# A change to a kernel

A Trainium2 kernel in raw Bass. Each change is traced through the code before it is run; then its result is given, and at the end why.

## The inputs

From the reference program:

~~~python
kernel_name = 'mk_cond_seq_d4_seqx_r4_331e31'
~~~

The reference program's inputs, by name, type and shape:

~~~text
x: float32 [16, 256, 256]
cond_1024: float32 [16, 256]
mask_BxS_bk0: bool [16, 256]
L0_cond_W_mod: float32 [256, 1536]
L0_cond_b_mod: float32 [1536]
L0_cond_W_qkv: float32 [256, 3072]
L0_cond_W_out: float32 [1024, 256]
L0_cond_b_out: float32 [256]
L0_cond_W1: float32 [256, 1024]
L0_cond_b1: float32 [1024]
L0_cond_W2: float32 [1024, 256]
L0_cond_b2: float32 [256]
L1_cond_norm1_w: float32 [256]
L1_cond_film1_w: float32 [256, 512]
L1_cond_film1_b: float32 [512]
L1_cond_q_w: float32 [256, 256]
L1_cond_q_b: float32 [256]
L1_cond_k_w: float32 [256, 256]
L1_cond_k_b: float32 [256]
L1_cond_v_w: float32 [256, 256]
L1_cond_v_b: float32 [256]
L1_cond_proj_w: float32 [256, 256]
L1_cond_proj_b: float32 [256]
L1_cond_norm2_w: float32 [256]
L1_cond_film2_w: float32 [256, 512]
L1_cond_film2_b: float32 [512]
L1_cond_mlp_w1: float32 [256, 1024]
L1_cond_mlp_b1: float32 [1024]
L1_cond_mlp_w2: float32 [1024, 256]
L1_cond_mlp_b2: float32 [256]
L2_cond_qkv_w: float32 [256, 768]
L2_cond_proj_w: float32 [256, 256]
L2_cond_proj_b: float32 [256]
L2_cond_fc1_w: float32 [256, 1024]
L2_cond_fc1_b: float32 [1024]
L2_cond_fc2_w: float32 [1024, 256]
L2_cond_fc2_b: float32 [256]
L2_cond_ada1_w: float32 [256, 256]
L2_cond_ada1_b: float32 [256]
L2_cond_ada2_w: float32 [256, 1536]
L2_cond_ada2_b: float32 [1536]
L3_cond_W_ada: float32 [256, 256]
L3_cond_b_ada: float32 [256]
L3_cond_ln1_g: float32 [256]
L3_cond_ln1_b: float32 [256]
L3_cond_Wqkv: float32 [3072, 256]
L3_cond_qn_g: float32 [64]
L3_cond_qn_b: float32 [64]
L3_cond_kn_g: float32 [64]
L3_cond_kn_b: float32 [64]
L3_cond_Wout: float32 [256, 1024]
L3_cond_mlp_g: float32 [256]
L3_cond_mlp_b: float32 [256]
L3_cond_Wgate: float32 [8, 256]
L3_cond_fc1s: float32 [8, 1024, 256]
L3_cond_b1s: float32 [8, 1024]
L3_cond_fc2s: float32 [8, 256, 1024]
L3_cond_b2s: float32 [8, 256]
~~~

## The kernel

This version passes the check below. Parts that the changes do not touch are left out, as marked.

~~~python
import math
from contextlib import ExitStack, contextmanager
import numpy as np
import concourse.bass as bass
from concourse import mybir
F32 = mybir.dt.float32
F32R = mybir.dt.float32r
U8 = mybir.dt.uint8
U32 = mybir.dt.uint32
I32 = mybir.dt.int32
ALU = mybir.AluOpType
ACT = mybir.ActivationFunctionType
AX = mybir.AxisListType
P = 128
B, N, D = 16, 256, 256
TT = N // P
# ... lines 17 to 42 left out
def semaphores(nc, g, prefix):
    ctx, made = ExitStack(), []
    def sem(name):
        made.append(ctx.enter_context(nc.semaphore(f"{prefix}_{name}")))
        return made[-1]
# ... lines 48 to 53 left out
def conditioning(nc, t, g):
    with semaphores(nc, g, "c") as sem, ExitStack() as ctx:
        sb = lambda n, s, d=F32: ctx.enter_context(nc.sbuf_tensor(f"c_{n}", s, d))
        pb = lambda n: ctx.enter_context(nc.psum_tensor(f"c_{n}_ps", [P, 512], F32))
# ... lines 58 to 62 left out
        rows_b, raw = sb("rows", [B, NROW]), sb("raw", [B, 1536])
# ... lines 64 to 199 left out
        at, raw = slice(1024 * k, 1024 * k + 1024), stage[:, k % slots, :]
        pieces.append((t[nm + "_w1"][k * P:(k + 1) * P, :], raw, raw, home[0][:, at], home[1][:, at]))
    for n in range(2):
        at, raw = slice(1024 * n, 1024 * n + 1024), stage[:, (KD + n) % slots, :]
# ... lines 204 to 269 left out
        tiles = self.g["x"][:, bass.ds(i * n, n), :]
        nc.vector.tensor_tensor(tiles, y[:, 0:n, :], tiles, ALU.add).then_inc(s["done"], 1)
def head256(nc, t, g, nm):
    with semaphores(nc, g, nm) as sem, ExitStack() as ctx:
        sb = lambda n, s, d=F32: ctx.enter_context(nc.sbuf_tensor(f"{nm}_{n}", s, d))
        pb = lambda n: ctx.enter_context(nc.psum_tensor(f"{nm}_{n}_ps", [P, 512], F32))
        qk_ps, v_ps, s_ps = [pb("qk0"), pb("qk1")], pb("v"), [pb("s0"), pb("s1")]
# ... lines 277 to 285 left out
        sq, ve, rstd = sb("sq", [P, TT]), sb("ve", [P, TT]), sb("rstd", [P, TT])
# ... lines 287 to 291 left out
        mx, nmx, total, share = sb("mx", [P, TT]), sb("nmx", [P, TT]), sb("total", [P, TT]), sb("share", [P, TT])
        prob, prob_t = sb("prob", [P, TT, N]), sb("prob_t", [P, TT, N])
        o = [sb(f"o{j}", [P, KD, N], F32R) for j in range(2)]
        scale = D ** -0.5
# ... lines 296 to 300 left out
        stats_done, aggr_done, sq_done, ve_done, rstd_done, xn_done, x_biased = (
            sem(n) for n in ("stats", "aggr", "sq", "ve", "rstd", "xn", "x_biased"))
        tp_done, xm_done, xhi_done, xlo_done = sem("tp"), sem("xm"), sem("xhi"), sem("xlo")
        qk_done, qkhi_done, qklo_done, v_done, v_taken = sem("qk"), sem("qkhi"), sem("qklo"), sem("v_done"), sem("v_taken")
        s_done, mx_done, nmx_done, p_done, share_done = sem("s_done"), sem("mx_done"), sem("nmx_done"), sem("p"), sem("share_done")
# ... lines 306 to 320 left out
            def gated_wait(s, val):
                pool.wait_ge(s, val)
                pool.sem_inc(passed, 1)
# ... lines 324 to 341 left out
        def _(act):
            A = nc.scalar.activation
# ... lines 344 to 348 left out
            def qk_hi(j, c):
# ... lines 350 to 391 left out
        def _(pe):
# ... lines 393 to 429 left out
            def scores(j, first):
                pe.wait_ge(qklo_done, KD * j + KD)
                if not first:
                    pe.wait_ge(p_done, TT * j)
                for qt in range(TT):
                    for c in range(KD):
                        last = three(s_ps[qt][:, 0:N], [x[:, c, qt * P:(qt + 1) * P] for x in q],
                                     [x[:, c, :] for x in k_], c == 0, c == KD - 1)
                    last.then_inc(s_done, 1)
# ... lines 439 to 500 left out
        def _(dve):
# ... lines 502 to 594 left out
            for c in range(KD):
                b = COL_AT["L1_cond_v_b"] + c
                V.tensor_scalar(v_diag[:, c, :], g["ident"][:], cols[:, b:b + 1], None, ALU.mult).then_inc(diag_done, 1)
            modulate(0, True)
            x_low(0)
            for n in range(4):
                dve.wait_ge(whi_done, n + 1)
                V.tensor_tensor(w_lo[:, n, :], raw[:, n, :], w_hi[:, n, :].bitcast(F32), ALU.subtract).then_inc(wlo_done, 1)
# ... lines 603 to 621 left out
def heads64_ahead(nc, t, g, sem):
    g["ahead"] = ExitStack()
    sb = lambda n, s, d=F32: g["ahead"].enter_context(nc.sbuf_tensor(n, s, d))
# ... lines 625 to 629 left out
    for half in range(2):
# ... lines 631 to 639 left out
    def scalar_share(act, m):
        if m:
            act.wait_ge(centred, m)
            nc.scalar.activation(pieces[m - 1][2], pieces[m - 1][1], ACT.Copy).then_inc(w_hi, 1)
        if m == MC:
            act.wait_ge(w_hi, MC)
    def vector_share(dve, m):
        V = nc.vector
        if m < MC:
            src = pieces[m][1]
            heads = src.rearrange("p (h d) -> p h d", d=64)
            dve.wait_ge(landed[m], 16)
            V.tensor_reduce(means[:, m, :], heads, AX.X, ALU.add).then_inc(summed, 1)
            dve.wait_ge(summed, m + 1)
            V.scalar_tensor_tensor(heads, means[:, m, :].unsqueeze(2).to_broadcast([P, 8, 64]), -1.0 / 64, heads,
                                   ALU.mult, ALU.add).then_inc(centred, 1)
        if m:
            dve.wait_ge(w_hi, m)
            V.tensor_tensor(pieces[m - 1][3], pieces[m - 1][1], pieces[m - 1][2].bitcast(F32), ALU.subtract).then_inc(w_lo, 1)
# ... lines 659 to 662 left out
def heads64(nc, t, g, nm):
    qknorm, gated = nm == "L3a", nm == "L0a"
    U, VP, PAIRS, EPS = 8, 4, 4, 1e-5
    cols = g["cols"]
    col = lambda n: cols[:, COL_AT[n]:COL_AT[n] + 1]
    with semaphores(nc, g, nm) as sem, ExitStack() as ctx:
        sb = lambda n, s, d=F32: ctx.enter_context(nc.sbuf_tensor(f"{nm}_{n}", s, d))
        pb = lambda n: ctx.enter_context(nc.psum_tensor(f"{nm}_{n}", [P, 512], F32))
        st_ps = [[pb(f"st{j}{h}") for h in range(2)] for j in range(2)]
        s_ps = [pb("s0"), pb("s1")]
        o_ps, sum_ps = pb("o"), pb("sum")
# ... lines 674 to 679 stand in the diff
            wv, wo = home_chunks(g["home"], 0), home_rows(g["home"], 2)
        else:
# ... lines 682 to 688 left out
        qk_hi, qk_lo = sb("qk_hi", [P, U, 512], F32R), sb("qk_lo", [P, U, 512], F32R)
        v = sb("v", [P, TT, 1024])
        mx, shift = sb("mx", [P, 2, 2, TT]), sb("shift", [P, 4, 2, TT, 64], F32R)
        prob = sb("prob", [P, 4, 2, 512])
# ... lines 693 to 695 left out
        o_hi, o_lo, o32 = sb("o_hi", [P, 2, 512], F32R), sb("o_lo", [P, 2, 512], F32R), sb("o32", [P, 2, 512])
        xm, xn = prob[:, 2, 0, :].rearrange("p (k n) -> p k n", n=N), prob[:, 2, 1, :].rearrange("p (t d) -> p t d", d=D)
        if qknorm:
            raw = g["raw"]
            o_raw = raw[:, PAIRS:U, :]
            sq = prob[:, 0:2, :, :].rearrange("p s h n -> p (s h) n")
# ... lines 702 to 708 stand in the diff
            gate, y = sb("gate", [P, 2, D]), sb("y", [P, TT, D])
            weights = home_weights(nc, t, g, "L0m", sb("w_stage", [P, 2, 1024])[:])
        landed, v_landed, o_landed = ([sem(f"{x}{n}") for n in range(size)] for x, size in (("landed", 8), ("vland", 2), ("oland", 2)))
        hi_done, lo_done, pre, made, spread_in, spread_done = (sem(x) for x in (
            "hi_done", "lo_done", "pre", "made", "spread_in", "spread_done"))
        wv_hi, wv_done, wo_hi, wo_done, rows_made = (sem(x) for x in ("wv_hi", "wv_done", "wo_hi", "wo_done", "rows_made"))
        stats_done, aggr_done, ve_done, rstd_done, xn_done = (sem(x) for x in ("stats", "aggr", "ve", "rstd", "xn"))
        ln_done, xm_done, xhi_done, xlo_done = sem("ln"), sem("xm"), sem("xhi"), sem("xlo")
        qk_done, qkhi_done, qklo_done, vps_done, v_done = (sem(x) for x in ("qk", "qkhi", "qklo", "vps", "v"))
        s_done, mx_done, shift_done, half_done, st_done, p_done = (sem(x) for x in ("s", "mx", "shift", "half", "st", "p"))
        pv_done, sums_done, o_done = sem("pv"), sem("sums"), sem("o")
        rsum_done, rsum_hi_done, both_done, halves_done = sem("rsum"), sem("rsum_hi"), sem("both"), sem("halves")
        over_done, on_done, ohi_done, olo_done = sem("over"), sem("on"), sem("ohi"), sem("olo")
        out_done, taken, gate_in, xh_done, ep_done = (sem(x) for x in ("out", "taken", "gate_in", "xh", "ep"))
        passed, passed_dve = sem("passed"), sem("passed_dve")
        if qknorm:
# ... lines 725 to 731 stand in the diff
                for k in range(KD):
                    at = slice(512 * half, 512 * half + 512)
# ... lines 734 to 743 stand in the diff
                sp.dma_start(dst, src).then_inc(landed[n], 16)
            for k in range(KD):
                sp.dma_start(v_stage[k], t[nm + "_wv"][k * P:(k + 1) * P, :]).then_inc(v_landed[k], 16)
            if gated:
# ... lines 748 to 751 left out
            heads = t["spread_" + nm][0:2 * U, :]
            by_sum = heads.rearrange("(r q) n -> q r n", q=4)
            for q in range(4):
                for low in range(2):
# ... lines 756 to 766 stand in the diff
                else:
                    sp.wait_ge(wv_done, 2)
                sp.dma_start(o_stage.rearrange("p (c n) -> p c n", n=D),
                             t[nm + "_wo"][4 * n * P:4 * (n + 1) * P, :].rearrange("(c p) n -> p c n", p=P)).then_inc(o_landed[n], 16)
            if gated:
# ... lines 772 to 783 left out
            if qknorm:
                sp.wait_ge(qklo_done, U * B)
# ... lines 786 to 789 left out
        def _(pool):
            def gated_wait(s, val):
                pool.wait_ge(s, val)
                pool.sem_inc(passed, 1)
# ... lines 794 to 810 left out
            for k in range(KD):
                gated_wait(wv_hi, k + 1)
                nc.gpsimd.tensor_tensor(wv[1][:, k, :], v_stage[k], wv[0][:, k, :].bitcast(F32), ALU.subtract).then_inc(wv_done, 1)
            def output_weights():
                for n in range(2):
                    src, cs = o_stage.rearrange("p (c n) -> p c n", n=D), slice(4 * n, 4 * n + 4)
                    gated_wait(o_landed[n], 16)
                    nc.gpsimd.tensor_copy(wo[0][:, cs, :], src).then_inc(wo_hi, 1)
                    gated_wait(wo_hi, n + 1)
                    nc.gpsimd.tensor_tensor(wo[1][:, cs, :], src, wo[0][:, cs, :].bitcast(F32), ALU.subtract).then_inc(wo_done, 1)
# ... lines 821 to 828 stand in the diff
                    nc.gpsimd.tensor_tensor(shift[:, u % 4, :, :, :], neg64[:].unsqueeze(1).unsqueeze(1).to_broadcast([P, 2, TT, 64]),
                                            mx[:, u % 2, :, :].unsqueeze(3).to_broadcast([P, 2, TT, 64]), ALU.mult).then_inc(shift_done, 1)
                def body(i):
# ... lines 832 to 834 left out
                    shift_of(i, 6)
                    shift_of(i, 7)
# ... lines 837 to 844 stand in the diff
                body(B - 1)
            else:
                def body(i):
                    for p in range(3):
# ... lines 849 to 856 stand in the diff
                body(B - 1)
        @block.scalar
        def _(act):
            A = nc.scalar.activation
            def x_hi(i):
                act.wait_ge(xm_done, i + 1)
                A(xt[0][:], xm, ACT.Copy).then_inc(xhi_done, 1)
            def row_high(j):
                act.wait_ge(rsum_done, j + 1)
                A(rsum_hi[:], rsum[:], ACT.Identity, scale=sign[:]).then_inc(rsum_hi_done, 1)
            def o_high(j, n):
# ... lines 868 to 870 left out
                A(o_hi[:, n % 2, :], o32[:, n % 2, :], ACT.Copy).then_inc(ohi_done, 1)
            def body(i, first, final):
                def qk_high(c):
                    act.wait_ge(qk_done, U * i + c + 1)
                    A(qk_hi[:, c, :], qk_bank(c)[:], ACT.Copy).then_inc(qkhi_done, 1)
                def raw_copy(c):
                    act.wait_ge(qk_done, U * i + c + 1)
                    if c >= PAIRS and not first:
# ... lines 879 to 891 stand in the diff
                        act.wait_ge(wv_done, 2)
                    A(lnv, sum_ps[:], ACT.Ln, bias=eps_col[:], scale=1.0 / 64).then_inc(lnv_done, 1)
# ... lines 894 to 900 stand in the diff
                    A(qk_hi[:, u, N:2 * N], raw[:, u, N:2 * N], ACT.Identity, bias=col("kn_b2")).then_inc(qkhi_done, 1)
                def v_copy(n):
                    tt, c0 = n % 2, 512 * (n // 2)
                    act.wait_ge(vps_done, VP * i + n + 1)
                    A(v[:, tt, c0:c0 + 512], v_bank(n)[:], ACT.Copy).then_inc(v_done, 1)
                def exp(u, h):
                    act.wait_ge(st_done, 2 * (U * i + u) + h + 1)
                    A(prob[:, u % 4, h, :], st_ps[u % 2][h][:], ACT.Exp, scale=64 ** -0.5).then_inc(p_done, 1)
                def output(p):
                    act.wait_ge(pv_done, PAIRS * i + p + 1)
                    if qknorm:
                        act.wait_ge(qklo_done, U * i + PAIRS + p + 1)
                    A(o_raw[:, p, :], o_ps[:], ACT.Copy).then_inc(o_done, 1)
                for c in range(U):
                    if c == 1 and not first:
                        row_high(i - 1)
                    if qknorm and c >= 3 and c < 7 and not first:
                        o_high(i - 1, c - 3)
                    if not qknorm and c >= 4 and not first:
                        o_high(i - 1, c - 4)
                    if qknorm:
# ... lines 922 to 928 left out
                if qknorm:
# ... lines 930 to 937 left out
                    v_copy(0)
                    v_copy(1)
# ... lines 940 to 955 stand in the diff
                        if not final:
                            x_hi(i + 1)
                        if qknorm:
                            qn_high(6)
                            qn_high(7)
                    if gated and final:
                        for n in {0: (0,), 1: (1,), 3: (2, 3)}.get(p, ()):
                            weights[1](act, n)
# ... lines 964 to 970 stand in the diff
            for k in range(KD):
                act.wait_ge(v_landed[k], 16)
                A(wv[0][:, k, :], v_stage[k], ACT.Copy).then_inc(wv_hi, 1)
            act.wait_ge(spread_in, SPREADS)
            ins = A(spread[:], spread32, ACT.Copy)
            if qknorm:
                ins = A(spread_q[:], spread_q32, ACT.Copy)
# ... lines 978 to 988 left out
        def _(pe):
            mm = nc.tensor.matmul
            def three(out, lhs, rhs, start, stop):
                mm(out, lhs[0], rhs[0], start=start, stop=False, skip_group_check=True)
                mm(out, lhs[1], rhs[0], start=False, stop=False, skip_group_check=True)
                return mm(out, lhs[0], rhs[1], start=False, stop=stop, skip_group_check=True)
            def transposes(j):
                pe.wait_ge(xn_done, j + 1)
                for k in range(KD):
                    for tt in range(TT):
                        last = nc.tensor.transpose(sum_ps[:, k * N + tt * P:k * N + (tt + 1) * P],
                                                   xn[:, tt, k * P:(k + 1) * P], g["ident"][:])
                last.then_inc(ln_done, 1)
            def over(j, n):
                bank = s_ps[n % 2]
# ... lines 1004 to 1021 left out
            rows = lambda h: slice(64 * h, 64 * h + 64)
            def body(i, first, final):
                def qk(c, j=i):
                    if gated and first and c == 4:
                        pe.wait_ge(lo_done, 8)
                    if c >= 4:
                        pe.wait_ge(sq_done if qknorm else qklo_done, U * j + ((1, 2, 4, 6)[c - 4] if qknorm else c - 3))
                    for part, w in ((0, wq), (1, wk)):
                        for k in range(KD):
                            last = three(qk_bank(c)[:, part * N:(part + 1) * N],
                                         [w[j][:, k, c * P:(c + 1) * P] for j in range(2)],
# ... lines 1033 to 1050 stand in the diff
                    if n < 2:
                        pe.wait_ge(sq_done if qknorm else qklo_done, U * i + n + (7 if qknorm else 5))
                    elif n == 2 and qknorm:
                        pe.wait_ge(lnv_done, 2 * i + 2)
                    elif n == (3 if qknorm else 2):
                        if not first:
                            pe.wait_ge(taken, i)
                    elif not final:
# ... lines 1059 to 1063 left out
                def qk_scale(u):
                    if first and u == 0:
                        pe.wait_ge(spread_done, 1)
                    if u in (0, 4):
                        pe.wait_ge(rqlo_done, 2 * i + 1 + u // 4)
                    if u == 0:
                        pe.wait_ge(sq_done, U * i + 3)
                    elif u == 1:
                        pe.wait_ge(sq_done, U * i + 5)
                    elif u in (5, 7):
                        pe.wait_ge(v_done, VP * i + (u - 3) // 2)
                    else:
                        pe.wait_ge(qn_done, U * i + {2: 1, 3: 2, 4: 3, 6: 4}[u])
                    mm(scale_bank(u)[:], spread_q[:, u * P:(u + 1) * P], rq[u // 4], start=True, stop=True).then_inc(scale_done, 1)
# ... lines 1078 to 1090 stand in the diff
                def scores_t(u):
                    if u >= 2:
# ... lines 1093 to 1098 stand in the diff
                        pe.wait_ge(qklo_done, U * i + u + 1)
                    for kt in range(TT):
                        ks = slice(N + kt * P, N + (kt + 1) * P)
                        for n, (a, b) in enumerate(((qk_hi, qk_hi), (qk_lo, qk_hi), (qk_hi, qk_lo))):
                            for h in range(2):
                                mm(st_ps[u % 2][h][:, kt * N:(kt + 1) * N], a[rows(h), u, ks], b[rows(h), u, 0:N],
                                   start=(kt == 0 and n == 0), stop=False, skip_group_check=True)
                def subtract(u, h, r):
# ... lines 1107 to 1130 stand in the diff
                    else:
                        pe.wait_ge(o_done, PAIRS * i + p)
                    for u in (2 * p, 2 * p + 1):
                        pe.wait_ge(p_done, 2 * (U * i + u) + 2)
                        for kt in range(TT):
                            for h in range(2):
                                hd = 2 * u + h
                                last = mm(o_ps[rows(h), (u % 2) * N:(u % 2 + 1) * N], v[:, kt, hd * 64:(hd + 1) * 64],
                                          prob[:, u % 4, h, kt * N:(kt + 1) * N], start=(kt == 0), stop=(kt == TT - 1),
                                          skip_group_check=True)
                    last.then_inc(pv_done, 1)
                def sums(p, halved):
                    if halved:
                        pe.wait_ge(halves_done, 3 * i + p + 1)
                    else:
                        pe.wait_ge(p_done, 2 * (U * i + 2 * p) + 4)
                    for kt in range(1 if halved else TT):
                        for odd in range(2):
# ... lines 1149 to 1155 stand in the diff
                def last_over(n):
                    if not first:
# ... lines 1158 to 1169 left out
                if qknorm:
# ... lines 1171 to 1174 left out
                    last_over(1)
                    next_norm()
# ... lines 1177 to 1183 stand in the diff
                    qk(6)
                    qk_scale(0)
                    last_project(1)
# ... lines 1187 to 1197 stand in the diff
                    values(1)
                    scores(1)
# ... lines 1200 to 1203 left out
                else:
# ... lines 1205 to 1214 left out
                        pe.wait_ge(wv_done, 2)
# ... lines 1216 to 1224 stand in the diff
                    values(2)
# ... lines 1226 to 1231 stand in the diff
                    pe.wait_ge(p_done, 2 * (U * i + 6) + 1)
                    qk(0, i + 1)
                sums(3, False)
                column_part(3)
                sums(2, True)
# ... lines 1237 to 1239 left out
            if gated:
# ... lines 1241 to 1243 left out
            pe.wait_ge(wo_done, 2)
# ... lines 1245 to 1254 left out
        def _(dve):
# ... lines 1256 to 1267 left out
            def normalise(j):
                dve.wait_ge(rstd_done, j + 1)
                for tt in range(TT):
                    ins = V.tensor_scalar(xn[:, tt, :], tile(j * TT + tt), mv[:, tt, 0:1], rstd[:, tt:tt + 1],
                                          ALU.subtract, ALU.mult)
                ins.then_inc(xn_done, 1)
            def modulate(j):
                dve.wait_ge(ln_done, j + 1)
                at = MOD_AT[nm]
                for k in range(KD):
                    ins = V.tensor_scalar(xm[:, k, :], sum_ps[:, k * N:(k + 1) * N], column(at + k, j),
                                          column(at + 2 + k, j), ALU.mult, ALU.add)
                ins.then_inc(xm_done, 1)
            def x_low(j):
                dve.wait_ge(xhi_done, j + 1)
                V.tensor_tensor(xt[1][:], xm, xt[0][:].bitcast(F32), ALU.subtract).then_inc(xlo_done, 1)
            def reciprocals(j):
                dve.wait_ge(sums_done, j + 1)
                V.reciprocal(rsum[:], sum_ps[:, 0:N]).then_inc(rsum_done, 1)
# ... lines 1287 to 1289 left out
            def over(j, n):
# ... lines 1291 to 1295 left out
                V.tensor_tensor(o32[:, n % 2, :], o_raw[:, n, :], s_ps[n % 2][:], ALU.mult).then_inc(on_done, 1)
            def o_low(j, n):
                dve.wait_ge(ohi_done, PAIRS * j + n + 1)
                V.tensor_tensor(o_lo[:, n % 2, :], o32[:, n % 2, :], o_hi[:, n % 2, :].bitcast(F32), ALU.subtract).then_inc(olo_done, 1)
            def take(j):
# ... lines 1301 to 1303 left out
                if gated:
# ... lines 1305 to 1313 left out
            def body(i, first, final):
                def qk_low(c):
                    dve.wait_ge(qkhi_done, U * i + c + 1)
                    V.tensor_tensor(qk_lo[:, c, :], qk_bank(c)[:], qk_hi[:, c, :].bitcast(F32), ALU.subtract).then_inc(qklo_done, 1)
                def qk_scaled(u):
                    dve.wait_ge(scale_done, U * i + u + 1)
                    V.tensor_tensor(raw[:, u, :], raw[:, u, :], scale_bank(u)[:], ALU.mult).then_inc(qn_done, 1)
                def qn_low(u):
                    dve.wait_ge(qkhi_done, U * i + u + 1)
                    for part, name in ((0, "qn_b2"), (1, "kn_b2")):
                        at = slice(part * N, part * N + N)
                        ins = V.scalar_tensor_tensor(qk_lo[:, u, at], raw[:, u, at], col(name), qk_hi[:, u, at].bitcast(F32),
                                                     ALU.add, ALU.subtract)
                    ins.then_inc(qklo_done, 1)
                def maxes(u):
                    if u >= 2 or not first:
# ... lines 1330 to 1343 stand in the diff
                def last_o_low(n):
                    if not first:
# ... lines 1346 to 1350 left out
                if not qknorm:
# ... lines 1352 to 1356 left out
                if qknorm:
# ... lines 1358 to 1374 left out
                    maxes(0)
                    rq_low(1)
                    maxes(1)
                    for u in range(4, U):
                        qk_scaled(u)
                else:
# ... lines 1381 to 1391 left out
                    last_o_low(1)
                    qk_low(6)
# ... lines 1394 to 1401 stand in the diff
                        maxes(2 * p + 2)
                    if p == 1 and not final:
# ... lines 1404 to 1406 left out
                    if qknorm and p < 3:
                        qn_low(2 * p + 2)
                    if p + 1 < PAIRS:
                        maxes(2 * p + 3)
                    if qknorm and p < 3:
                        qn_low(2 * p + 3)
                    if p == 1 and gated and not first:
                        add(i - 1)
                    if gated and final:
                        for n in {1: (0,), 2: (1,), 3: (2, 3)}.get(p, ()):
                            weights[2](dve, n)
            if qknorm:
                V.memset(eps_col[:], EPS).then_inc(consts, 1)
# ... lines 1420 to 1425 stand in the diff
            x_low(0)
            def remainder(n):
                dve.wait_ge(hi_done, n + 1)
                V.tensor_tensor(pieces[n][3], pieces[n][1], pieces[n][2].bitcast(F32), ALU.subtract).then_inc(lo_done, 1)
# ... lines 1430 to 1433 left out
            dve.wait_ge(wo_done, 2)
# ... lines 1435 to 1443 left out
            if gated:
                add(B - 1)
def heads16_ahead(nc, t, g, sem):
    nm, U = "L2a", 4
    g["ahead"] = ExitStack()
    sb = lambda n, s, d=F32: g["ahead"].enter_context(nc.sbuf_tensor(n, s, d))
# ... lines 1450 to 1458 left out
    v, mx = sb("L2a_v", [P, TT, 16, 32]), sb("L2a_mx", [P, 2, TT, P], F32R)
# ... lines 1460 to 1480 left out
        for at in (0, 64):
# ... lines 1482 to 1501 left out
        for n, (row, c) in enumerate(((0, 17), (64, 17), (32, 0))):
# ... lines 1503 to 1505 left out
        G.tensor_copy(sum_sel[:, 0:4], g["ident"][:].rearrange("p (h d) -> p h d", d=32)[:, :, 16]).then_inc(made, 1)
        G.tensor_copy(sum_sel[:, 4:32], g["ident"][:, 16:17].to_broadcast([P, 28])).then_inc(made, 1)
        pool.wait_ge(made, 18)
    def scalar_share(act, m):
        A = nc.scalar.activation
# ... lines 1511 to 1521 left out
        V = nc.vector
# ... lines 1523 to 1534 left out
def heads16(nc, t, g):
    nm, U, PIECES, EPS, VW = "L2a", 4, 2, 1e-5, 512
    with semaphores(nc, g, nm) as sem, ExitStack() as ctx:
        sb = lambda n, s, d=F32: ctx.enter_context(nc.sbuf_tensor(f"{nm}_{n}", s, d))
        pb = lambda n: ctx.enter_context(nc.psum_tensor(f"{nm}_{n}", [P, 512], F32))
        st_ps = [[pb(f"st{j}{h}") for h in range(2)] for j in range(2)]
        s_ps = [pb("s0"), pb("s1")]
# ... lines 1542 to 1544 left out
        wq, wk, wv, wo, spread, sum_sel, aug_sel, aug, neg_r, masks, v, mx, y_bias = g["h16"]
# ... lines 1546 to 1548 left out
        qk_hi, qk_lo = sb("qk_hi", [P, U, 512], F32R), sb("qk_lo", [P, U, 512], F32R)
        prob = sb("prob", [P, 4, 512])
        o_raw, o32 = sb("o_raw", [P, PIECES, 512]), sb("o32", [P, PIECES, 512])
# ... lines 1552 to 1557 left out
        qk_done, qkhi_done, qklo_done, vps_done, v_done = (sem(x) for x in ("qk", "qkhi", "qklo", "vps", "v"))
        s_done, mx_done, mxt_done, shift_done, st_done, p_done = (sem(x) for x in ("s", "mx", "mxt", "shift", "st", "p"))
# ... lines 1560 to 1585 left out
            def gated_wait(s, val):
                pool.wait_ge(s, val)
                pool.sem_inc(passed, 1)
# ... lines 1589 to 1628 left out
        def _(act):
            A = nc.scalar.activation
# ... lines 1631 to 1677 left out
        def _(pe):
# ... lines 1679 to 1712 left out
            rows = lambda w, h: slice(64 * (w % 2) + 32 * h, 64 * (w % 2) + 32 * h + 32)
# ... lines 1714 to 1719 left out
            def scores(pair, w):
                c = w // 2 % U
                for qt in range(TT):
                    for h in range(2):
                        last = mm(s_ps[h][:, qt * N:(qt + 1) * N], qk_hi[rows(w, h), c, qt * P:(qt + 1) * P],
                                  qk_hi[rows(w, h), c, N:2 * N], start=True, stop=True)
                        if qt == TT - 1:
                            last.then_inc(s_done, 1)
# ... lines 1728 to 1731 left out
            def body(i, first, final):
                def scores_t(w):
                    for kt in range(TT):
                        ks = slice(N + kt * P, N + (kt + 1) * P)
# ... lines 1736 to 1833 left out
        def _(dve):
# ... lines 1835 to 1869 left out
            def maxes(pair, w):
                for h in range(2):
                    dve.wait_ge(s_done, 2 * pair + h + 1)
                    at = 64 * (w % 2) + 32 * h
                    V.tensor_reduce(mx[:, w // 2 % 2, :, at], s_ps[h][:].rearrange("p (t n) -> p t n", t=TT), AX.X, ALU.max).then_inc(mx_done, 1)
# ... lines 1875 to 1930 left out
def mlp(nc, t, g, nm, norm, eps, ahead=None):
    gated = nm != "L1m"
    late = nm == "L2m"
    with semaphores(nc, g, nm) as sem, ExitStack() as ctx:
        sb = lambda n, s, d=F32: ctx.enter_context(nc.sbuf_tensor(f"{nm}_{n}", s, d))
        pb = lambda n: ctx.enter_context(nc.psum_tensor(f"{nm}_{n}", [P, 512], F32))
# ... lines 1937 to 1980 left out
            def gated_wait(s, val):
                pool.wait_ge(s, val)
                pool.sem_inc(passed, 1)
# ... lines 1984 to 2165 left out
def route(nc, t, g, out, moe):
    with semaphores(nc, g, "r") as sem, ExitStack() as ctx:
        sb = lambda n, s, d=F32: ctx.enter_context(nc.sbuf_tensor(f"r_{n}", s, d))
        pb = lambda n: ctx.enter_context(nc.psum_tensor(f"r_{n}", [P, 512], F32))
# ... lines 2170 to 2177 left out
        same, same_b = sb("same", [P, E]), sb("same_b", [P, HALF, E], BF16)
# ... lines 2179 to 2209 left out
        def _(sp):
# ... lines 2211 to 2214 left out
            rows = t["token_rows"].rearrange("(t p) r -> p t r", p=P)
# ... lines 2216 to 2229 left out
                nc.gpsimd.tensor_copy(shifts[0:LOW, j, LOW * j:LOW * (j + 1)], g["ident"][0:LOW, 0:LOW]).then_inc(shifts_made, 1)
# ... lines 2231 to 2294 left out
                    last = nc.tensor.transpose(back_ps[h][:, tt * P:(tt + 1) * P], lgs[:, h, tt * P:(tt + 1) * P], g["ident"][:])
# ... lines 2296 to 2314 left out
            nc.tensor.transpose(thr_ps[:, 0:P], thr_wide[:].bitcast(F32), g["ident"][:]).then_inc(thr_done, 1)
# ... lines 2316 to 2352 left out
            step(V.tensor_reduce(same[:], g["ident"][:].rearrange("p (t e) -> p e t", e=E), AX.X, ALU.add))
# ... lines 2354 to 2471 left out
def experts(nc, t, g, out, moe):
    nm = "moe"
    with semaphores(nc, g, nm) as sem, ExitStack() as ctx:
        sb = lambda n, s, d=F32: ctx.enter_context(nc.sbuf_tensor(f"{nm}_{n}", s, d))
        pb = lambda n: ctx.enter_context(nc.psum_tensor(f"{nm}_{n}", [P, 512], F32))
# ... lines 2477 to 2514 left out
            def gated_wait(s, val):
                pool.wait_ge(s, val)
                pool.sem_inc(passed, 1)
# ... lines 2518 to 2622 left out
                    last = nc.tensor.transpose(tp_ps[k][:, s * P:(s + 1) * P], xn[:, s, k * P:(k + 1) * P], g["ident"][:])
# ... lines 2624 to 2630 left out
        def _(dve):
# ... lines 2632 to 2658 left out
            def low(e, hi_done, dst, src, done):
# ... lines 2660 to 2723 left out
        sb = lambda n, s, d=F32: ctx.enter_context(nc.sbuf_tensor(n, s, d))
        sem = lambda n: ctx.enter_context(nc.semaphore(n))
        g = {"x": sb("x_sb", [P, TILES, D]), "cols": sb("cols_sb", [P, NCOL]), "mod": sb("mod_sb", [P, NMOD, B + 2]),
             "ident": sb("ident_sb", [P, P]), "ones": sb("ones", [P, P]), "ones_r": sb("ones_r", [P, P], F32R),
# ... lines 2728 to 2732 left out
        g.update(home=[sb(f"home{j}", [P, 2048], F32R) for j in range(4)], home_in=[sem(f"home_in{n}") for n in range(4)],
                 home_hi=sem("home_hi"), home_lo=sem("home_lo"))
# ... lines 2735 to 2821 left out
    for n, heads, width in (("L0a", 16, 64), ("L1a", 1, 256), ("L2a", 16, 32), ("L3a", 16, 64)):
# ... lines 2823 to 2826 left out
def kernel(**inputs):
# ... lines 2828 to 2834 left out
    t["token_rows"] = nc.dram_tensor("token_rows", (B * N, ROW), F32, kind="Internal").ap()
# ... lines 2836 to 2839 left out
~~~

## The check

Each version is built for the chip and then run in the instruction-level simulator with its race detector on. The run must end, and the outputs must be finite and agree with the reference within bounds. A version can fail by a data race, a semaphore race, a deadlock, NaN or inf, wrong values, a read of memory that it has not written, or a refusal by the build. The simulator fills memory that was never written with NaN and refuses most reads of bytes that still belong to an earlier tile. The race detector takes semaphore waits and drains, with what follows from them, as order. Queue order serves between TensorE's matmuls and transposes, except in the row-tile case below; on another engine it does not order a compute instruction's write after an earlier compute instruction's read, whatever the distance. It also counts as data races, when nothing orders them, two engines on one PSUM bank and 32-partition quadrant, reads included; two matmuls from different row tiles of one tiling mode into one bank and quadrant; and two Pool instructions in which different Q7 cores both read or both write the same 16 partitions, the cores being counted from each operand's start partition. A wait on an engine's compute instruction covers its earlier compute instructions. Most reads of SBUF or PSUM bytes last written under another tensor's name are refused, padding included.

## Change 1, to the kernel above

~~~diff
--- before.py
+++ after.py
@@ -674,6 +674,7 @@
         turns = st_ps[0] + st_ps[1]
         v_bank = lambda n: ((turns[3], turns[1]) if qknorm else (turns[0], turns[1]))[n] if n < 2 else ((sum_ps, o_ps) if qknorm else (o_ps, sum_ps))[n - 2]
         qk_bank = lambda c: turns[(c if c < 6 else 2 * c - 5) % 4 if qknorm else c % 4]
+        score_bank = lambda u, h: turns[2 + h] if gated and u == 1 else s_ps[h]
         scale_bank = lambda u: turns[(2, 0, 2, 0, 2, 3, 0, 1)[u]]
         if qknorm:
             wq, wk = g["h64"]
@@ -702,7 +703,8 @@
             lnv, rstdq = prob[:, 3, 0, :], prob[:, 3, 1, :]
             rq = [sb("rq", [P, 512], F32R)[:], shift[:, 2:4, :, :, :].rearrange("p s h t q -> p (s h t q)")]
             spread_q = sb("spread_q", [P, U * P], F32R)
-            eps_col = sb("eps_col", [P, 1])
+            eps_col, var_sel = sb("eps_col", [P, 1]), sb("var_sel", [P, 2, 32])
+            low_half, sign_q = sb("low_half", [P, 1]), sb("sign_q", [P, 1])
         else:
             o_raw = sb("o_raw", [P, PAIRS, 512])[:]
         if gated:
@@ -725,7 +727,7 @@
             consts = sem("consts")
             raw_done, sq_done, var_done, lnv_done, rstdq_done, rqhi_done, rqlo_done = (
                 sem(x) for x in ("raw", "sq", "var", "lnv", "rstdq", "rqhi", "rqlo"))
-            scale_done, qn_done = sem("scale"), sem("qn")
+            scale_done, qn_done, sel_made = sem("scale"), sem("qn"), sem("sel_made")
         pieces = []
         for half in range(2 * gated):
             for j, (name, w) in enumerate((("_wq", wq), ("_wk", wk))):
@@ -734,10 +736,11 @@
                     pieces.append((t[nm + name][k * P:(k + 1) * P, at], v[:, j, 512 * k:512 * k + 512] if half else prob[:, j, k, :],
                                    w[0][:, k, at], w[1][:, k, at]))
         o_stage = o32[:].rearrange("p a n -> p (a n)")
+        half_sums = o32[:].rearrange("p a (h n) -> p a h n", h=2)
         v_stage = [prob[:, 3, :, :].rearrange("p h n -> p (h n)"), o_stage]
         block = ctx.enter_context(nc.Block())
         spread32, spread_q32 = (o_raw[:, 2 * j:2 * j + 2, :].rearrange("p c n -> p (c n)") for j in range(2))
-        SPREADS = 128 + 64 * qknorm
+        SPREADS = 128 + 128 * qknorm
         @block.sync
         def _(sp):
             for n, (src, dst, _, _) in enumerate(pieces):
@@ -756,11 +759,11 @@
                     at_row = 32 * q + PAIRS * low
                     sp.dma_start(spread32[at_row:at_row + PAIRS, :], by_sum[q]).then_inc(spread_in, 16)
             if qknorm:
-                by_var = heads.rearrange("(r e h) n -> e r h n", e=2, h=2)
-                for half in range(2):
-                    for e in range(2):
-                        at = 64 * half + 32 * e
-                        sp.dma_start(spread_q32[at:at + U, :], by_var[e].rearrange("r h n -> r h n")).then_inc(spread_in, 16)
+                by_var = heads.rearrange("(r e h) n -> e r h n", e=4, h=2)
+                for low in range(2):
+                    for e in range(4):
+                        at = 32 * e + 16 * low
+                        sp.dma_start(spread_q32[at:at + 4, :], by_var[e].rearrange("r h n -> r h n")).then_inc(spread_in, 16)
             for n in range(2):
                 if n:
                     sp.wait_ge(wo_done, 1)
@@ -821,8 +824,13 @@
             def halves(i, p):
                 gated_wait(pv_done, PAIRS * i + p + 1)
                 both = prob[:, 2 * p % 4:2 * p % 4 + 2, :, :]
-                nc.gpsimd.tensor_tensor(both[:, :, :, 0:N], both[:, :, :, 0:N], both[:, :, :, N:2 * N], ALU.add).then_inc(halves_done, 1)
+                nc.gpsimd.tensor_tensor(half_sums, both[:, :, :, 0:N], both[:, :, :, N:2 * N], ALU.add).then_inc(halves_done, 1)
             if qknorm:
+                nc.gpsimd.memset(var_sel[:], 0.0).then_inc(sel_made, 1)
+                gated_wait(sel_made, 1)
+                for r in range(2):
+                    for at in (2 * r, 16 + 2 * r):
+                        nc.gpsimd.tensor_copy(var_sel[:, r, at:at + 2], g["pair_sel"][:, 30:32]).then_inc(sel_made, 1)
                 gated_wait(made, 2 + 2 * PAIRS)
                 def shift_of(i, u):
                     gated_wait(mx_done, 2 * (U * i + u) + 2)
@@ -837,8 +845,9 @@
                     halves(i, 1)
                     halves(i, 2)
                 token_rstd(1)
+                output_weights()
+                gated_wait(wo_done, 2)
                 body(0)
-                output_weights()
                 with pool.Fori(1, B - 1) as i:
                     token_rstd(i + 1)
                     body(i)
@@ -849,8 +858,9 @@
                         halves(i, p)
                     tail(i)
                 token_rstd(1)
+                output_weights()
+                gated_wait(wo_done, 2)
                 body(0)
-                output_weights()
                 with pool.Fori(1, B - 1) as i:
                     token_rstd(i + 1)
                     body(i)
@@ -879,13 +889,13 @@
                         act.wait_ge(on_done, PAIRS * (i - 1) + c - PAIRS + 1)
                     A(raw[:, c, 0:N], qk_bank(c)[:, 0:N], ACT.Identity, scale=col("qn_g2"))
                     A(raw[:, c, N:2 * N], qk_bank(c)[:, N:2 * N], ACT.Identity, scale=col("kn_g2")).then_inc(raw_done, 1)
-                    if c >= 4:
-                        act.wait_ge(var_done, (U // 2) * i + (c - 4) // 2 + 1)
+                    if c == 4:
+                        act.wait_ge(var_done, 2 * i + 1)
                     elif c == 0 and not first:
                         act.wait_ge(sums_done, i)
                     A(sq[:, c % 4, :], qk_bank(c)[:], ACT.Square).then_inc(sq_done, 1)
                 def norm_rows(half):
-                    act.wait_ge(var_done, (U // 2) * i + 2 * half + 2)
+                    act.wait_ge(var_done, 2 * i + half + 1)
                     if half:
                         act.wait_ge(rqlo_done, 2 * i + 1)
                     elif first:
@@ -894,7 +904,7 @@
                     act.wait_ge(lnv_done, 2 * i + half + 1)
                     A(rstdq, lnv, ACT.Exp, scale=-0.5).then_inc(rstdq_done, 1)
                     act.wait_ge(rstdq_done, 2 * i + half + 1)
-                    A(rq[half], rstdq, ACT.Copy).then_inc(rqhi_done, 1)
+                    A(rq[half], rstdq, ACT.Identity, scale=sign_q[:]).then_inc(rqhi_done, 1)
                 def qn_high(u):
                     act.wait_ge(qn_done, U * i + u + 1)
                     A(qk_hi[:, u, 0:N], raw[:, u, 0:N], ACT.Identity, bias=col("qn_b2"))
@@ -940,16 +950,19 @@
                 for p in range(PAIRS + 1):
                     if p == 1 and not final:
                         act.wait_ge(xlo_done, i + 2)
+                    if p in (2, 3):
+                        act.wait_ge(halves_done, 3 * i + p - 1)
                     if p < PAIRS:
                         exp(2 * p, 0)
                         exp(2 * p, 1)
                         exp(2 * p + 1, 0)
+                        if p:
+                            exp(2 * p + 1, 1)
                     if p:
                         output(p - 1)
                     else:
                         v_copy(3 if qknorm else 2)
-                    if p < PAIRS:
-                        exp(2 * p + 1, 1)
+                        exp(1, 1)
                     if p == 0:
                         if not qknorm:
                             v_copy(3)
@@ -964,7 +977,7 @@
             if qknorm:
                 nc.scalar.preload_act_table_set("natural_log_exp_and_others")
             x_hi(0)
-            act.wait_ge(rows_made, 2)
+            act.wait_ge(rows_made, 4 if qknorm else 2)
             for n, (_, src, hi, _) in enumerate(pieces):
                 act.wait_ge(landed[n], 16)
                 A(hi, src, ACT.Copy).then_inc(hi_done, 1)
@@ -1033,18 +1046,18 @@
                                          [xt[j][:, k, :] for j in range(2)], k == 0, k == KD - 1)
                     last.then_inc(qk_done, 1)
                 def variances(r):
-                    pe.wait_ge(sq_done, U * i + 2 * r + 2)
+                    pe.wait_ge(sq_done, U * i + 4 * r + 4)
+                    if r == 0 and first:
+                        pe.wait_ge(sel_made, 5)
                     if r == 0 and not final:
                         pe.wait_ge(xm_done, i + 2)
                     elif r == 0:
                         pe.wait_ge(rsum_done, i)
-                    elif r == 2:
+                    else:
                         pe.wait_ge(lnv_done, 2 * i + 1)
-                    for half in range(2):
-                        for e in range(2):
-                            at = 64 * half + 32 * e
-                            last = mm(sum_ps[at:at + 32, :], g["pair_sel"][:, 30 - 2 * r:62 - 2 * r], sq[:, (2 * r + e) % 4, :],
-                                      start=(r == 0), stop=(r == U // 2 - 1), skip_group_check=True)
+                    for e in range(4):
+                        last = mm(sum_ps[32 * e:32 * e + 32, :], var_sel[:, r, :], sq[:, e, :],
+                                  start=(r == 0), stop=(r == 1), skip_group_check=True)
                     last.then_inc(var_done, 1)
                 def values(n):
                     tt, c0 = n % 2, 512 * (n // 2)
@@ -1078,13 +1091,15 @@
                 def scores(u):
                     if qknorm:
                         pe.wait_ge(qkhi_done, U * i + u + 1)
-                    if u:
-                        pe.wait_ge(mx_done, 2 * (U * i + u))
+                    if gated and u == 1:
+                        pe.wait_ge(qklo_done, U * (i + 1))
+                    elif u:
+                        pe.wait_ge(mx_done, 2 * (U * i + u) - 2 * (gated and u == 2))
                     elif not first:
                         pe.wait_ge(on_done, PAIRS * i)
                     for qt in range(TT):
                         for h in range(2):
-                            last = mm(s_ps[h][:, qt * N:(qt + 1) * N], qk_hi[rows(h), u, qt * P:(qt + 1) * P],
+                            last = mm(score_bank(u, h)[:, qt * N:(qt + 1) * N], qk_hi[rows(h), u, qt * P:(qt + 1) * P],
                                       qk_hi[rows(h), u, N:2 * N], start=True, stop=True, skip_group_check=True)
                             if qt == TT - 1:
                                 last.then_inc(s_done, 1)
@@ -1093,6 +1108,8 @@
                         pe.wait_ge(p_done, 2 * (U * i + u) - 2)
                     elif qknorm:
                         pe.wait_ge(qn_done, U * (i + 1))
+                    elif u:
+                        pe.wait_ge(mx_done, 2 * (U * i + u) + 2)
                     else:
                         pe.wait_ge(v_done, VP * i + 2)
                     if qknorm:
@@ -1107,24 +1124,26 @@
                     out = st_ps[u % 2][h][:].rearrange("p (k t q) -> p k t q", k=TT, t=TT)[:, :, :, 64 * r:64 * r + 64]
                     diag = shift[rows(r), u % 4, h, :, :].unsqueeze(1).to_broadcast([64, TT, TT, 64])
                     return mm(out, g["ones_r"][rows(r), :], diag, start=False, stop=(r != h), skip_group_check=True)
+                def same_rows(u):
+                    pe.wait_ge(shift_done, U * i + u + 1)
+                    for h in range(2):
+                        last = subtract(u, h, h)
+                    last.then_inc(half_done, 1)
+                def cross_rows(u):
+                    pe.wait_ge(half_done, U * i + u + 1)
+                    for h in range(2):
+                        subtract(u, h, 1 - h).then_inc(st_done, 1)
                 def row_part(p):
                     if p + 1 < PAIRS:
                         scores(2 * p + 2)
                     scores_t(2 * p)
+                    same_rows(2 * p)
                     scores_t(2 * p + 1)
-                    for u in (2 * p, 2 * p + 1):
-                        pe.wait_ge(shift_done, U * i + u + 1)
-                        for h in range(2):
-                            last = subtract(u, h, h)
-                    last.then_inc(half_done, 1)
+                    same_rows(2 * p + 1)
+                    cross_rows(2 * p)
                     if p + 1 < PAIRS:
                         scores(2 * p + 3)
-                    if p >= 2:
-                        sums(p - 2, True)
-                    pe.wait_ge(half_done, PAIRS * i + p + 1)
-                    for u in (2 * p, 2 * p + 1):
-                        for h in range(2):
-                            subtract(u, h, 1 - h).then_inc(st_done, 1)
+                    cross_rows(2 * p + 1)
                 def column_part(p):
                     if p == 0:
                         pe.wait_ge(v_done, VP * (i + 1))
@@ -1149,7 +1168,7 @@
                             for h in range(2):
                                 at = 64 * odd + 32 * h
                                 last = mm(sum_ps[at:at + 32, 0:N], sum_sel[:, p, :],
-                                          prob[:, (2 * p + odd) % 4, h, kt * N:(kt + 1) * N],
+                                          half_sums[:, odd, h, :] if halved else prob[:, (2 * p + odd) % 4, h, kt * N:(kt + 1) * N],
                                           start=(p == 0), stop=(p == 2), skip_group_check=True)
                     if p == 2:
                         last.then_inc(sums_done, 1)
@@ -1177,7 +1196,6 @@
                     qk(4)
                     last_project(0)
                     variances(0)
-                    variances(1)
                     last_over(2)
                     qk(5)
                     last_over(3)
@@ -1187,11 +1205,10 @@
                     qk_scale(1)
                     qk(7)
                     qk_scale(2)
-                    variances(2)
                     if first:
                         pe.wait_ge(wv_done, 2)
                     values(0)
-                    variances(3)
+                    variances(1)
                     qk_scale(3)
                     scores(0)
                     last_project(2)
@@ -1216,9 +1233,9 @@
                     values(0)
                     last_project(1)
                     scores(0)
+                    scores(1)
                     values(1)
                     last_project(2)
-                    scores(1)
                     last_project(3)
                 row_part(0)
                 if not qknorm:
@@ -1226,6 +1243,8 @@
                 values(3)
                 for p in range(1, PAIRS):
                     row_part(p)
+                    if p >= 2:
+                        sums(p - 2, True)
                     column_part(p - 1)
                 if not final:
                     pe.wait_ge(xlo_done, i + 2)
@@ -1330,14 +1349,14 @@
                         dve.wait_ge(shift_done, U * i + u - 1)
                     for h in range(2):
                         dve.wait_ge(s_done, 2 * (U * i + u) + h + 1)
-                        V.tensor_reduce(mx[:, u % 2, h, :], s_ps[h][:].rearrange("p (t n) -> p t n", t=TT), AX.X, ALU.max).then_inc(mx_done, 1)
+                        V.tensor_reduce(mx[:, u % 2, h, :], score_bank(u, h)[:].rearrange("p (t n) -> p t n", t=TT), AX.X, ALU.max).then_inc(mx_done, 1)
                     if not qknorm:
                         dve.wait_ge(mx_done, 2 * (U * i + u) + 2)
                         V.tensor_tensor(shift[:, u % 4, :, :, :], neg64[:].unsqueeze(1).unsqueeze(1).to_broadcast([P, 2, TT, 64]),
                                         mx[:, u % 2, :, :].unsqueeze(3).to_broadcast([P, 2, TT, 64]), ALU.mult).then_inc(shift_done, 1)
                 def rq_low(half):
                     dve.wait_ge(rqhi_done, 2 * i + half + 1)
-                    V.tensor_tensor(rq[half][64:128, :], rstdq[64:128, :], rq[half][64:128, :].bitcast(F32), ALU.subtract).then_inc(rqlo_done, 1)
+                    V.scalar_tensor_tensor(rq[half], rstdq, low_half[:], rq[half].bitcast(F32), ALU.mult, ALU.add).then_inc(rqlo_done, 1)
                 def last_over(n):
                     if not first:
                         over(i - 1, n)
@@ -1394,8 +1413,8 @@
                     last_over(3)
                     last_o_low(2)
                     qk_low(7)
+                    maxes(0)
                     last_o_low(3)
-                    maxes(0)
                     maxes(1)
                 for p in range(PAIRS):
                     if p + 1 < PAIRS:
@@ -1420,6 +1439,10 @@
             V.tensor_reduce(low_row[:], g["ident"][:].rearrange("p (q r) -> p q r", r=32)[:, :, PAIRS:2 * PAIRS], AX.XY, ALU.add).then_inc(rows_made, 1)
             dve.wait_ge(rows_made, 1)
             V.tensor_scalar(sign[:], low_row[:], -2.0, 1.0, ALU.mult, ALU.add).then_inc(rows_made, 1)
+            if qknorm:
+                V.tensor_reduce(low_half[:], g["ident"][:].rearrange("p (q r) -> p q r", r=32)[:, :, 16:32], AX.XY, ALU.add).then_inc(rows_made, 1)
+                dve.wait_ge(rows_made, 3)
+                V.tensor_scalar(sign_q[:], low_half[:], -2.0, 1.0, ALU.mult, ALU.add).then_inc(rows_made, 1)
             moments(0)
             normalise(0)
             modulate(0)
~~~

### Trace

1. The hunks, in diff order.
- H1: `score_bank` sends gated unit 1 to `turns[2+h]`, which is `st_ps[1][h]`.
- H2, H3: new tiles `var_sel`, `low_half`, `sign_q`; semaphore `sel_made`.
- H4: `half_sums` is a view of `o32`, which `o_stage` also views; qknorm `SPREADS` goes from 192 to 256.
- H5: 8 DMAs of 4 partitions into `spread_q32` at `32e+16low`.
- H6: Pool `halves` writes `half_sums`; Pool builds `var_sel`.
- H7, H8: `output_weights()` plus a wait on `wo_done` 2 move before `body(0)`.
- H9, H10: ACT `var_done` counts become 2 per trip; `rq` is scaled by `sign_q`.
- H11: ACT waits on `halves_done` at p=2,3; exp order changes.
- H12: ACT waits for `rows_made` 4.
- H13: `variances(r)`, r in 0..1, four matmuls each.
- H14, H15: `scores` and `scores_t` waits.
- H16: `same_rows`/`cross_rows`; `half_done` counts per unit.
- H17: halved `sums` read `half_sums`.
- H18 to H21: PE call order; `sums(p-2)` follows `row_part(p)`.
- H22 to H24: DVE `maxes`, `rq_low`, `low_half`, `sign_q`.

2. Spread DMAs. `heads` has 16 rows: r=2, e=4, h=2, so `by_var[e]` gives 4 rows for `at:at+4`. Eight old `spread32` DMAs and eight new ones at 16 each give 256, equal to `SPREADS`. Row `8r+2e+h` is head h of chunk `4r+e`. Partitions `32e+4..15` get no DMA. The old form left `at+8..31` equally uncovered; their fill would be in lines 748 to 751 or 794 to 810, which are left out.

3. `var_sel`. The memset gives `sel_made` 1, four copies bring it to 5, and PE waits for 5 on the first trip. All operands start at partition 0 on 128 partitions, so each Q7 core stays on its own 16 partitions. The copies write disjoint columns. `variances(0)` waits for `sq_done` 8i+4 and reads `sq[0..3]`. ACT's `raw_copy(4)` waits for `var_done` 2i+1 before overwriting `sq[0]`, and c=5..7 follow in ACT's queue behind that wait. `variances(1)` waits 8i+8 and `lnv_done` 2i+1, so the Ln read of `sum_ps` is finished. Each quadrant gets start at r=0 and accumulates at r=1. The counts agree: `norm_rows` waits 2i+1 and 2i+2.

4. Deadlock in the qknorm order? `qk(5)` needs `sq_done` 8i+2, `qk(6)` 8i+4, `qk(7)` 8i+6. The last needs c=4,5, which need `variances(0)`, issued earlier. `qk_scale(0)` needs `rqlo_done` 2i+1 from `norm_rows(0)`, which needs only `var_done` 2i+1. No cycle appears in these lines.

5. `sign_q`, `low_half`. `rows_made` runs 1,2,3,4; DVE waits 3 before reading `low_half`, ACT waits 4. Low rows hold minus hi, and `rstdq*1 + (-hi)` is the remainder; high rows keep `0 + hi`. The later DVE read of `low_half` is covered by the wait on 3.

6. Gated `scores(1)` into `turns[2]`, `turns[3]`. These last held qk chunks 6 and 7 (`c % 4`). The wait on `qklo_done` 8(i+1) covers DVE's reads, and through `qkhi_done` ACT's. `scores_t(1)` overwrites them after `mx_done` 16i+4, which is `maxes(1)` complete. `scores(2)` waits 16i+2, `maxes(0)`, the last reader of `s_ps`; `scores(3)` waits 16i+6. `values(1)` uses `turns[1]` and does not collide. `heads64` is called for L0a and L3a only, so non-qknorm means gated.

7. Row tiles. `cross_rows(u)` waits `half_done` 8i+u+1. For `cross_rows(2p)` that increment follows `scores_t(2p)` and `same_rows(2p)`, all writers of `st_ps[0]` from the other row tile. `cross_rows(2p+1)` is covered likewise for `st_ps[1]`. `st_done` still rises u then h, matching `exp`'s 2(8i+u)+h+1.

8. `prob` write after Pool's read. Previously `sums(p-2)` stood before the `st_done` increments and carried `halves_done` to ACT. Now ACT waits directly: p=2 waits 3i+1 (slots 0,1), p=3 waits 3i+2 (slots 2,3). `halves(i,2)` reads slots 0,1; PE's `sums(2, True)` waits 3i+3, and the next trip's writes descend from later PE increments such as `qk_done` and `sums_done`. PE's `column_part` reads of `prob` are covered through `halves`' wait on `pv_done`.

9. `half_sums` reuse: one buffer serves all three p. Does `halves(i,p+1)` write only after `sums(p)` has read? `halves(i,1)` waits `pv_done` 4i+2, from `column_part(1)`. PE order at p=2 is `row_part(2)`, `sums(0)`, `column_part(1)`, so that increment covers `sums(0)`. `halves(i,2)` waits 4i+3 from `column_part(2)`, after `sums(1)`. Closed by the placement in H21.

10. Deadlock there? `sums(0)` needs `halves(i,0)`, which needs `column_part(0)`, issued at p=1. In qknorm Pool's body interleaves `shift_of`; lines 832 to 834 are left out. `shift_of(6)`, `shift_of(7)` precede `halves(i,1)`; they need `scores(6)`, `scores(7)` from `row_part(2)`, which precedes `column_part(1)`. `row_part(2)` needs `p_done` for units 2,3 only, under no `halves_done` wait. `column_part(2)` needs ACT p=2, needing `halves(i,0)`: available. No cycle.

11. `o32` against its other users. `halves(i,0)` writes all of `o32`, which DVE `over` writes, ACT `o_high` reads and DVE `o_low(i-1,n)` reads. `halves(i,0)` follows `column_part(0)` of trip i. In the gated order `last_project(3)` precedes `row_part(0)` on PE, and it consumes `o_lo`, so it must wait on `olo_done`; its wait lines, 1004 to 1021 and 1158 to 1169, are left out. Independently, `scores(3)` waits `mx_done` 16i+6, a DVE increment issued after `last_o_low(3)`, which covers earlier DVE instructions; `o_low` itself waited on `ohi_done`. In qknorm `scores_t(0)` waits `qn_done` 8(i+1), late in DVE's block. That direction closes.

12. The reverse: DVE `over(i,n)` writes `o32` after `sums(2, True)` has read it. `over` reads `s_ps`, written by PE's `over`, which needs the reciprocals; `reciprocals` waits `sums_done` i+1, raised by the last `sums(2)` matmul, and precedes on DVE through the `rsum_hi`, `both` chain. The wait lines 1287 to 1295 are left out, but the data dependence puts `sums_done` upstream.

13. `o_stage`. Pool's reads in `output_weights` finish by `wo_done` 2 before `halves(0,0)` writes. Does moving it stall trip 0? It needs `wv_done` 2, raised by Pool earlier, then the DMA, then `wo_done` 1 and the second DMA. None depends on `body(0)`. `token_rstd(1)` stays ahead of it, at its old place.

14. Exp order. For p≥1, `exp(2p+1,1)` now precedes `output(p-1)`; `p_done` order is unchanged. `output(p-1)` feeds `column_part(p)`, and the wait in `exp(2p+1,1)` itself is on `row_part(p)`, issued before `column_part(p-1)`. Growth in SBUF is under 400 bytes per partition.

15. Weighing. No printed line leaves a race, cycle or count mismatch. The riskiest new access is Pool's write of `half_sums` over `o32`, closed by `gated_wait(pv_done, PAIRS * i + p + 1)` with `sums(p - 2, True)` placed before `column_part(p - 1)`. Residual risk is a race in omitted lines. The forecast is a pass.

Verdict before the run: it passes the check (chance of passing: 72 in 100).

### Result

The version passed the check.

## Why change 1 passed

A near version failed with a data race:

~~~text
PsumBankConflict: PSUM bank conflict (core 0): PE WRITE(L0a_st00) and the earlier PE WRITE(L0a_st00) both use PSUM bank 0, partitions 0-31, and nothing orders them: the earlier instruction is PE instruction #203 and engine PE is only synchronized with PE instructions through #202. PSUM collision: two Tensor Engine matmuls from different row tiles (stationary operands at SBUF partitions 0 and 64, tiling mode 64x128) write the same PSUM bank quadrant (partitions 0-127 and 0-127) without ordering. The PE array runs different row tiles of one tiling mode concurrently; on trn2 this is NRT error 1004 (PSUM_COLLISION) at 4 or more fp32 columns per matmul and silently wrong sums at 1-2 columns.
[cut]
~~~

From that version to this one (the hunks that bear on the fault; 8 others are left out):

~~~diff
--- before.py
+++ after.py
@@ -1112,27 +1119,30 @@
                         for n, (a, b) in enumerate(((qk_hi, qk_hi), (qk_lo, qk_hi), (qk_hi, qk_lo))):
                             for h in range(2):
-                                last = mm(st_ps[u % 2][h][:, kt * N:(kt + 1) * N], a[rows(h), u, ks], b[rows(h), u, 0:N],
-                                          start=(kt == 0 and n == 0), stop=False, skip_group_check=True)
-                    if u % 2:
-                        last.then_inc(half_done, 1)
+                                mm(st_ps[u % 2][h][:, kt * N:(kt + 1) * N], a[rows(h), u, ks], b[rows(h), u, 0:N],
+                                   start=(kt == 0 and n == 0), stop=False, skip_group_check=True)
                 def subtract(u, h, r):
                     out = st_ps[u % 2][h][:].rearrange("p (k t q) -> p k t q", k=TT, t=TT)[:, :, :, 64 * r:64 * r + 64]
                     diag = shift[rows(r), u % 4, h, :, :].unsqueeze(1).to_broadcast([64, TT, TT, 64])
                     return mm(out, g["ones_r"][rows(r), :], diag, start=False, stop=(r != h), skip_group_check=True)
+                def same_rows(u):
+                    pe.wait_ge(shift_done, U * i + u + 1)
+                    for h in range(2):
+                        last = subtract(u, h, h)
+                    last.then_inc(half_done, 1)
+                def cross_rows(u):
+                    pe.wait_ge(half_done, U * i + u + 1)
+                    for h in range(2):
+                        subtract(u, h, 1 - h).then_inc(st_done, 1)
                 def row_part(p):
                     if p + 1 < PAIRS:
                         scores(2 * p + 2)
                     scores_t(2 * p)
+                    same_rows(2 * p)
                     scores_t(2 * p + 1)
-                    for u in (2 * p, 2 * p + 1):
-                        pe.wait_ge(shift_done, U * i + u + 1)
-                        for h in range(2):
-                            subtract(u, h, h)
+                    same_rows(2 * p + 1)
+                    cross_rows(2 * p)
                     if p + 1 < PAIRS:
                         scores(2 * p + 3)
-                    pe.wait_ge(half_done, PAIRS * i + p + 1)
-                    for u in (2 * p, 2 * p + 1):
-                        for h in range(2):
-                            subtract(u, h, 1 - h).then_inc(st_done, 1)
+                    cross_rows(2 * p + 1)
                 def column_part(p):
                     if p == 0:
~~~

The tightest place is the pair of `subtract` matmuls into one bank. `subtract(u, h, h)` takes its stationary operand from `rows(h)` and `subtract(u, h, 1 - h)` from the other 64 partitions, and both write the bank `st_ps[u % 2][h]` on all 128 partitions, in disjoint columns (`64 * r:64 * r + 64`). They are different row tiles. The check and the message give queue order no weight across row tiles of one tiling mode that write one bank and quadrant. The Trainium skill, "PSUM — Partial Sum Buffer", says such writes into one bank and quadrant collide and software must order them.

In the near version `half_done` was raised by the last matmul of `scores_t` for odd `u`, before the `subtract(u, h, h)` calls. The wait therefore covered `scores_t` only. The message has PE synchronized through #202 and the earlier write at #203 in `L0a_st00`, with stationary operands at partitions 0 and 64. #203 is likely `subtract(0, 0, 0)`, the first matmul after that increment, and the later write `subtract(0, 0, 1)`.

Here `same_rows` ends with `last.then_inc(half_done, 1)` on a same-row subtract, and `cross_rows` opens with `pe.wait_ge(half_done, U * i + u + 1)`: 1 for unit 0 of trip 0, 128 for unit 7 of trip 15. The kernel before the change also put the increment on that subtract. No chip run is shown.

The trace in hindsight. Step 7 decided it: it closed the row-tile order that the near version broke. Steps 9 and 6 closed the `half_sums` reuse and the `turns[2 + h]` reuse with correct counts. Step 4 is false in one clause: on the first trip `norm_rows(0)` also waits for `wv_done` 2, not for `var_done` alone; Pool raises that count before its loop, so no cycle follows. Step 2 (unfilled partitions of `spread_q32`), step 10 (Pool's `shift_of` order), step 11 (the `last_project` wait and the qknorm DVE order) and step 12 (the `over` waits) rested on left-out lines. The pass settles those doubts for the simulator only.

To carry over. When matmuls from different row tiles of one tiling mode write one PSUM bank and quadrant and are reordered, check that the wait or drain before the switch covers the last write from the earlier row tile, not only a matmul issued before it.
